# A change to a kernel

A Trainium2 kernel in Tile for eight cores. Each change is traced through the code before it is run; then its result is given, and at the end why.

## The inputs

From the reference program:

~~~python
kernel_name = 'mk_early_fusion_d1_tok_img768_r4_190a8d'
~~~

The reference program's inputs, by name, type and shape, before any split over the cores:

~~~text
x: bfloat16 [32, 3, 96, 96]
txt: bfloat16 [32, 128, 192]
L0_tok_W: bfloat16 [192, 768]
L0_tok_b: bfloat16 [192]
L0_tok_cls_tok: bfloat16 [1, 1, 192]
L0_tok_pos_emb: bfloat16 [1, 37, 192]
L0_attn_W_qkv: bfloat16 [192, 4608]
L0_attn_b_qkv: bfloat16 [4608]
L0_attn_W_proj: bfloat16 [1536, 192]
L0_attn_b_proj: bfloat16 [192]
L0_ffn_gate_w: bfloat16 [8, 192]
L0_ffn_w13: bfloat16 [8, 1024, 192]
L0_ffn_w2: bfloat16 [8, 192, 512]
L0_ffn_norm_w: bfloat16 [8, 192]
~~~

## The kernel

This version passes the check below.

~~~python
import contextlib
import ml_dtypes
import numpy as np
import concourse.bass as bass
import concourse.tile as tile
from concourse import mybir
F32 = mybir.dt.float32
F16 = mybir.dt.float16
BF16 = mybir.dt.bfloat16
AF = mybir.ActivationFunctionType
ALU = mybir.AluOpType
AX = mybir.AxisListType
PSUM = bass.MemoryType.PSUM
DRAM = bass.MemoryType.DRAM
D = 192
T = 165
NI = 37
NX = 128
CAP = 1650.0
ROWS = 8 * T
RSC = float(1.0 / np.sqrt(np.float32(192.0)))
HOLD = 4
def input_shard_spec():
    c8 = ("core_a", "core_b", "hbm")
    return {
        "x": (c8, None, None, None),
        "txt": (c8, None, None),
        "L0_ffn_w13": (c8, None, None),
        "L0_ffn_w2": (c8, None, None),
        "L0_ffn_norm_w": (c8, None),
    }
def kernel(tc, ins, outs):
    nc = tc.nc
    out = outs[0]
    groups = [list(range(8))]
    k = np.arange(128)[:, None]
    m = np.arange(128)[None, :]
    one = np.ones((128, 128))
    selm = np.zeros((128, 4 * NI))
    for c in range(4 * NI):
        selm[c % NI, c] = 1.0
        selm[NI if c % NI == 0 else NI + 1, c] = 1.0
    pmv = np.tile(np.concatenate([np.ones(8), np.zeros(8)])[None, :], (128, 1))
    cst_np = np.concatenate([k == m, k < m, one, (k < NI) * one, (k < 2 * NI) * one, (m >= NI) * one, (m >= 2 * NI) * one,
                             selm, pmv], axis=1).astype(np.float16)
    NCST = cst_np.shape[1]
    cst_d = nc.inline_tensor(cst_np, name="cst16")
    idb_d = nc.inline_tensor(np.eye(128).astype(ml_dtypes.bfloat16), name="cstid")
    with contextlib.ExitStack() as st:
        sm = st.enter_context(tc.tile_pool(name="small", bufs=4))
        cp = st.enter_context(tc.tile_pool(name="const", bufs=1))
        dr = st.enter_context(tc.tile_pool(name="dram", bufs=1, space=DRAM))
        pbig = st.enter_context(tc.tile_pool(name="pbig", bufs=3, space=PSUM))
        pe_ = st.enter_context(tc.tile_pool(name="pe", bufs=2, space=PSUM))
        stw = st.enter_context(contextlib.ExitStack())
        w1 = stw.enter_context(tc.tile_pool(name="work1", bufs=1))
        wk = stw.enter_context(tc.tile_pool(name="work", bufs=2))
        stp = stw.enter_context(contextlib.ExitStack())
        pro = stp.enter_context(tc.tile_pool(name="pro", bufs=1, side="right"))
        def big():
            return pbig.tile([128, 1024], F32, name="big")
        warm = cp.tile([128, 512], BF16, name="warm")
        nc.vector.memset(warm[:], 0.0)
        idb = cp.tile([128, 128], BF16, name="idb")
        nc.sync.dma_start(out=idb[:], in_=idb_d[:, :])
        xs = pro.tile([96, 12, 96], BF16, name="w13d")
        nc.scalar.dma_start(out=xs[:], in_=ins["x"].rearrange("b c y w -> y (b c) w"))
        tokw = pro.tile([128, 1536], BF16, name="w13s")[0:96, :].rearrange("p (i f) -> p i f", i=2)
        nc.sync.dma_start(out=tokw, in_=ins["L0_tok_W"].rearrange("(i e) f -> e i f", e=96))
        txt = pro.tile([NX, 4, D], BF16, name="txt")
        nc.scalar.dma_start(out=txt[:], in_=ins["txt"].rearrange("b t d -> t b d"))
        W = ins["L0_attn_W_qkv"]
        bq = ins["L0_attn_b_qkv"][:].unsqueeze(0)
        wA = [w1.tile([128, 1536], BF16, name=f"wA{c}") for c in range(3)]
        wB = [w1.tile([128, 1536], BF16, name=f"wB{c}") for c in range(3)]
        def wload(c):
            s_ = slice(c * 1536, (c + 1) * 1536)
            nc.sync.dma_start(out=wB[c][0:64, :], in_=W[128:192, s_])
            nc.sync.dma_start(out=wA[c][:], in_=W[0:128, s_])
            nc.gpsimd.dma_start(out=wB[c][127:128, :], in_=bq[:, s_])
        tab = pro.tile([NI + 2, D], BF16, name="tab")
        nc.sync.dma_start(out=tab[0:NI, :], in_=ins["L0_tok_pos_emb"][0])
        nc.scalar.dma_start(out=tab[NI:NI + 1, :], in_=ins["L0_tok_cls_tok"][0])
        nc.scalar.dma_start(out=tab[NI + 1:NI + 2, :], in_=ins["L0_tok_b"][:].unsqueeze(0))
        cst = cp.tile([128, NCST], F16, name="cst")
        nc.sync.dma_start(out=cst[:], in_=cst_d[:, :])
        wload(2)
        wload(1)
        wload(0)
        bproj = w1.tile([128, D], BF16, name="bproj")
        nc.sync.dma_start(out=bproj[:], in_=ins["L0_attn_b_proj"][:].unsqueeze(0).to_broadcast([128, D]))
        w2s = pro.tile([96, 2, 512], BF16, name="w2s")
        nc.sync.dma_start(out=w2s[:], in_=ins["L0_ffn_w2"][0].rearrange("(a p) h -> p a h", p=96))
        nwa = pro.tile([128, 2], BF16, name="nwa")
        nw = ins["L0_ffn_norm_w"][0].unsqueeze(1)
        nc.gpsimd.dma_start(out=nwa[:, 0:1], in_=nw[0:128, :])
        nc.gpsimd.dma_start(out=nwa[0:64, 1:2], in_=nw[128:192, :])
        nc.gpsimd.dma_start(out=nwa[64:128, 1:2], in_=nw[128:192, :])
        gate8 = pro.tile([8, D], BF16, name="gate8")
        nc.gpsimd.dma_start(out=gate8[:], in_=ins["L0_ffn_gate_w"][:, :])
        mhalf = cp.tile([128, 4], F32, name="mhalf")
        nc.vector.memset(mhalf[:], -0.5)
        ebase = cp.tile([128, 4], F32, name="ebase")
        nc.vector.memset(ebase[:], float(np.e))
        pT = w1.tile([96, 2368], BF16, name="pT")[0:48, :].rearrange("p (a b) -> p a b", a=16)
        nc.vector.memset(pT[:, :, 0:4 * NI:NI], 0.0)
        mv1 = cp.tile([128, 6, 2], F32, name="mv1")
        nc.vector.memset(mv1[:], 1.0)
        mv2 = cp.tile([128, 6, 2], F32, name="mv2")
        nc.vector.memset(mv2[:], 1.0)
        a16s = []
        for i in range(2):
            t_ = w1.tile([83, 4, 166], F16, name=f"a16_{i}")
            nc.vector.memset(t_[:, :, 165:166], 0.0)
            a16s.append(t_)
        zT = [cp.tile([128, 3, n_], F16, name=f"zT{n_}") for n_ in (512, 256)]
        nc.gpsimd.memset(zT[0][:, :, 495:512], 0.0)
        nc.gpsimd.memset(zT[1][:, :, 165:256], 0.0)
        idn = cst[:, 0:128]
        selb = pro.tile([NI + 2, 4 * NI], BF16, name="selb")
        def cm_(i, rows, cols):
            return cst[0:rows, i * 128:i * 128 + cols]
        ntok = [NX] * 4 + [3 * NI, NI]
        st.enter_context(tc.manual_schedule(engines={mybir.EngineType.PE, mybir.EngineType.Activation, mybir.EngineType.DVE, mybir.EngineType.Pool}))
        def keep_warm(n):
            wps = big()
            for _ in range(n):
                nc.tensor.matmul(wps[:, 0:512], warm[:, 0:128], warm[:], start=True, stop=True)
        keep_warm(12)
        tr = pro.tile([96, 2, 16, 3, 16], BF16, name="ew1")
        wt = w1.tile([96, 16, D], BF16, name="wp")[0:48]
        xr = pro.tile([96, 4, 6, 48], BF16, name="ew0")
        for b in range(4):
            nc.vector.tensor_copy(xr[:, b].rearrange("y g (c p) -> y g c p", c=3), xs[:, 3 * b:3 * b + 3, :].rearrange("y c (g p) -> y g c p", g=6))
        for i in range(2):
            nc.vector.tensor_copy(tr[:, i], tokw[:, i, :].rearrange("e (c py px) -> e py c px", c=3, py=16))
        def xflip(b, eng):
            pp = pe_.tile([48, 6, 96], BF16, name="pE")
            for gx in range(6):
                nc.tensor.transpose(pp[:, gx, :], xr[:, b, gx, :], idb[0:96, 0:96])
            o0 = b * NI + 1
            eng(pT[:, :, o0:o0 + 36].rearrange("p py (gy gx) -> p py gy gx", gx=6),
                pp[:].rearrange("p gx (gy py) -> p py gy gx", py=16))
        xflip(0, nc.scalar.copy)
        xflip(1, nc.vector.tensor_copy)
        xflip(2, nc.scalar.copy)
        def wflip():
            for i in range(2):
                pp = pbig.tile([48, 16, 128], BF16, name="big")
                for py in range(16):
                    nc.tensor.transpose(pp[:, py, 0:96], tr[:, i, py].rearrange("e c px -> e (c px)"), idb[0:96, 0:96])
                nc.vector.tensor_copy(wt[:, 0:8, i * 96:(i + 1) * 96], pp[:, 0:8, 0:96])
                nc.scalar.copy(wt[:, 8:16, i * 96:(i + 1) * 96], pp[:, 8:16, 0:96])
        hsrc = [txt[:, b, :] for b in range(4)] + [None, None]
        def tokens(i):
            nt = ntok[4 + i]
            c0 = 3 * NI * i
            po = big()
            for c in range(16):
                nc.tensor.matmul(po[0:nt, 0:D], pT[:, c, c0:c0 + nt], wt[:, c, :], start=(c == 0), stop=False)
            nc.tensor.matmul(po[0:nt, 0:D], selb[:, c0:c0 + nt], tab[:], start=False, stop=True)
            h_ = pro.tile([128, D], F32, name=f"himg{i}")
            nc.scalar.copy(h_[0:nt, :], po[0:nt, 0:D])
            hsrc[4 + i] = h_
        def stats(h, nt, mv):
            bs = sm.tile([128, 6], F32, name="bs")
            nc.vector.bn_stats(bs[0:nt, :], h[0:nt, :])
            nc.vector.bn_aggr(mv[0:nt, :], bs[0:nt, :])
        def rsq(dst, src, mu=None, nb=None):
            t_ = sm.tile([128, 4], F32, name="lnt")
            n_ = dst.shape[1]
            nc.gpsimd.tensor_scalar(t_[:, 0:n_], src, 1e-5, None, op0=ALU.add)
            nc.gpsimd.tensor_tensor(dst, t_[:, 0:n_], mhalf[:, 0:n_], op=ALU.pow)
            nc.vector.scalar_tensor_tensor(nb, mu, -1.0, dst, op0=ALU.mult, op1=ALU.mult)
        def hilo(v32, nt, hl):
            nc.vector.tensor_sub(hl[0:nt, 192:256], v32[0:nt, 128:192], hl[0:nt, 128:192])
            nc.vector.tensor_sub(hl[0:nt, 256:384], v32[0:nt, 0:128], hl[0:nt, 0:128])
        def transp(hl, nt):
            pp = pbig.tile([128, 3, 128], F16, name="big")
            for c in range(3):
                nc.tensor.transpose(pp[:, c, 0:nt], hl[0:nt, c * 128:(c + 1) * 128], cm_(0, nt, nt))
            return pp
        hnT = [w1.tile([128, 3, T], F16, name=f"hnT{b}") for b in range(4)]
        hnI = w1.tile([128, 2, 4 * NI], F16, name="hnI")
        hres = [None] * 6
        hls = {}
        def ln1a(i):
            nt = ntok[i]
            h = hsrc[i]
            hn = wk.tile([128, D], F32, name="hn")
            hl = wk.tile([128, 384], F16, name="hl")
            nc.scalar.activation(hl[0:nt, 0:192], h[0:nt, :], AF.Identity, bias=nb1t[0:nt, i:i + 1], scale=rs1[i][0:nt, :])
            nc.vector.tensor_scalar(hn[0:nt, :], h[0:nt, :], mv1[0:nt, i, 0:1], rs1[i][0:nt, :], op0=ALU.subtract, op1=ALU.mult)
            hilo(hn, nt, hl)
            nc.vector.memset(hl[0:nt, 255:256], 1.0)
            hls[i] = hl
        def ln1b(i):
            nt = ntok[i]
            pp = transp(hls[i], nt)
            if i < 4:
                nc.scalar.copy(hnT[i][:, :, NI:T], pp[:, :, 0:nt])
            else:
                c0 = (i - 4) * 3 * NI
                for bl in range(nt // NI):
                    nc.vector.tensor_copy(hnT[(i - 4) * 3 + bl][:, :, 0:NI], pp[:, :, bl * NI:(bl + 1) * NI])
                nc.scalar.copy(hnI[:, :, c0:c0 + nt], pp[:, 0:2, 0:nt])
        def residual(i):
            nt = ntok[i]
            hr = cp.tile([128, D], F32, name=f"hres{i}")
            nc.gpsimd.tensor_tensor(hr[0:nt, :], hsrc[i][0:nt, :], bproj[0:nt, :], op=ALU.add)
            hres[i] = hr
        rs1t = cp.tile([128, 6], F32, name="rs1t")
        nb1t = cp.tile([128, 6], F32, name="nb1t")
        rs1 = [rs1t[:, i:i + 1] for i in range(6)]
        def rsq1(i0, i1):
            rsq(rs1t[:, i0:i1], mv1[:, i0:i1, 1], mv1[:, i0:i1, 0], nb1t[:, i0:i1])
        wpair = [None] * 2
        def dup(c):
            nc.vector.tensor_copy(wB[c][64:127, :], wB[c][0:63, :])
            if c < 2:
                wpair[c] = []
                for i, w_ in enumerate((wA[c], wB[c])):
                    t_ = w1.tile([128, 4, 2, 64], BF16, name=f"wbp{c}{i}")
                    nc.vector.tensor_copy(t_[:].rearrange("p s g d -> p g s d"),
                                          w_[:].rearrange("p (g s d) -> p g s d", g=2, s=4)[:, :, :, 128:192])
                    wpair[c].append(t_)
        vd = [dr.tile([T, 1536], F16, name=f"vd{b}") for b in range(4)]
        vsbs = {}
        def vproj(i, hfs=(0, 1)):
            nt = ntok[i]
            if hfs[0] == 0:
                vsbs[i] = w1.tile([128, 1536], F16, name="vsb")
            vsb = vsbs[i]
            for hf in hfs:
                pv = big()
                for c in range(2):
                    for kt in range(2):
                        lw = hnI[:, kt, (i - 4) * 3 * NI:(i - 4) * 3 * NI + nt] if i >= 4 else hnT[i][:, kt, NI:T]
                        c0 = (hf * 2 + c) * 384
                        nc.tensor.matmul(pv[0:nt, c * 512:c * 512 + 384], lw, (wA, wB)[kt][2][:, c0:c0 + 384], start=(kt == 0), stop=(kt == 1))
                eng = nc.scalar.copy if hf else nc.vector.tensor_copy
                eng(vsb[0:nt, hf * 768:(hf + 1) * 768].rearrange("p (a b) -> p a b", a=2),
                    pv[0:nt, :].rearrange("p (a b) -> p a b", a=2)[:, :, 0:384])
            if hfs[-1] == 0:
                return
            if i < 4:
                nc.sync.dma_start(out=vd[i][NI:T, :], in_=vsb[0:nt, :])
            else:
                for bl in range(nt // NI):
                    nc.sync.dma_start(out=vd[(i - 4) * 3 + bl][0:NI, :], in_=vsb[bl * NI:(bl + 1) * NI, :])
        vt = [None] * 4
        def vload(b):
            rows = vd[b][:].rearrange("t (s d) -> (t s) d", d=D).rearrange("(h r) d -> r h d", r=T)
            v0 = wk.tile([83, 8, D], F16, name="v0")
            v1 = wk.tile([82, 8, D], F16, name="v1")
            nc.sync.dma_start(out=v0[:], in_=rows[0:83])
            nc.sync.dma_start(out=v1[:], in_=rows[83:165])
            vt[b] = (v0, v1)
        def v4(ap, g):
            return ap.rearrange("p (t s) -> p t s", s=8)[:, :, g * 4:g * 4 + 4]
        def qkproj(b, res):
            rhs_h = [hnT[b][:, kt, :] for kt in range(3)]
            qa = [wk.tile([128, ROWS], F16, name=f"qa{i}") for i in range(2)]
            qb = wk.tile([128, ROWS], F16, name="qb")
            ka = [wk.tile([128, ROWS], F16, name=f"ka{i}") for i in range(2)]
            kb = wk.tile([128, ROWS], F16, name="kb")
            res.extend([(qa[0], ka[0]), (qa[0], ka[1]), (qa[1], ka[0]), (qb, kb)])
            pend = []
            def flush():
                for f_ in pend:
                    f_()
                pend.clear()
            def lo_op(out_, pin, hi_):
                pend.append(lambda: nc.vector.tensor_sub(out_, pin, hi_))
            def chunk_a(which, g):
                dst = (qa, ka)[which]
                wk3 = (wA[which], wB[which], wA[which])
                ps = big()
                p4 = ps[:].rearrange("p (s t) -> p s t", s=4)
                for s4 in range(4):
                    c0 = (g * 4 + s4) * D
                    for kt in range(3):
                        nc.tensor.matmul(p4[:, s4, 0:T], wk3[kt][:, c0:c0 + 128], rhs_h[kt], start=(kt == 0), stop=(kt == 2))
                pin = p4[:, :, 0:T].rearrange("p s t -> p t s")
                nc.scalar.activation(v4(dst[0][:], g), pin, AF.Identity)
                flush()
                lo_op(v4(dst[1][:], g), pin, v4(dst[0][:], g))
            def chunk_b(which):
                ps = big()
                p4 = ps[:].rearrange("p (s t) -> p s t", s=4)
                for s4 in range(4):
                    for kt in range(3):
                        lw = wpair[which][kt % 2][:, s4].rearrange("p g d -> p (g d)")
                        nc.tensor.matmul(p4[:, s4, 0:T], lw, rhs_h[kt], start=(kt == 0), stop=(kt == 2))
                hi = (qb, kb)[which]
                flush()
                for g in range(2):
                    pin = p4[g * 64:(g + 1) * 64, :, 0:T].rearrange("p s t -> p t s")
                    (nc.vector.tensor_copy if which and g else nc.scalar.copy)(v4(hi[0:64, :], g), pin)
                    if which == 0:
                        lo_op(v4(qb[64:128, :], g), pin, v4(hi[0:64, :], g))
                if which == 1:
                    nc.gpsimd.tensor_copy(kb[64:128, :], kb[0:64, :])
            chunk_b(1)
            yield
            chunk_a(1, 0)
            yield
            chunk_a(1, 1)
            yield
            chunk_b(0)
            yield
            chunk_a(0, 0)
            yield
            chunk_a(0, 1)
            yield
            flush()
        oT = [None] * 4
        oI = w1.tile([96, 2, 3, 8 * NI], F16, name="oI")
        last_exp = [None]
        class Unit:
            def __init__(self, b, hp, pairs):
                self.b, self.hp, self.pairs = b, hp, pairs
                self.a16 = a16s[hp % 2]
                self.nm = sm.tile([83, 4], F32, name="nm")
                self.ss = sm.tile([83, 4], F32, name="ss")
            def energy(self, ih):
                h = self.hp * 2 + ih
                nm, a16 = self.nm, self.a16
                pE = pe_.tile([83, 2, T], F32, name="pE")
                for j in range(2):
                    q0 = h * T + j * 82
                    for n_, (q_, k_) in enumerate(self.pairs):
                        nc.tensor.matmul(pE[:, j, :], q_[:, q0:q0 + 83], k_[:, h * T:(h + 1) * T], start=(n_ == 0), stop=(n_ == 3))
                nc.vector.tensor_reduce(nm[:, 2 * ih:2 * ih + 2], pE[:], axis=AX.X, op=ALU.max, negate=True)
                for j in range(2):
                    u = 2 * ih + j
                    nc.scalar.activation(a16[:, u, 0:T], pE[:, j, :], AF.Exp, bias=nm[:, u:u + 1], accum_out=self.ss[:, u:u + 1])
            def diag(self):
                rr = sm.tile([83, 4], F32, name="rr")
                nc.vector.reciprocal(rr[:], self.ss[:])
                self.dg = wk.tile([83, 4, 83], F16, name="dg")
                nc.vector.tensor_tensor(self.dg[:], cm_(0, 83, 83).unsqueeze(1).to_broadcast([83, 4, 83]), rr[:].unsqueeze(2).to_broadcast([83, 4, 83]), op=ALU.mult)
            def flip(self):
                pA = big()[0:83, :].rearrange("p (k c) -> p k c", k=2)
                for kt in range(2):
                    for u in range(4):
                        c0 = (u // 2) * T + (u % 2) * 82
                        nc.tensor.matmul(pA[:, kt, c0:c0 + 83], self.a16[:, u, kt * 83:kt * 83 + 83], self.dg[:, u, :], start=True, stop=True)
                self.at = wk.tile([83, 2, 2 * T], F16, name="at")
                nc.scalar.activation(self.at[:], pA[:, :, 0:2 * T], AF.Copy, scale=RSC)
            def av(self):
                b, hp = self.b, self.hp
                pO = big()[0:96, :].rearrange("p (k c) -> p k c", k=2)
                for dh in range(2):
                    for ih in range(2):
                        for kt in range(2):
                            kk = 83 - kt
                            nc.tensor.matmul(pO[:, dh, ih * T:(ih + 1) * T], vt[b][kt][:, hp * 2 + ih, dh * 96:(dh + 1) * 96],
                                             self.at[0:kk, kt, ih * T:(ih + 1) * T], start=(kt == 0), stop=(kt == 1))
                nc.vector.tensor_copy(oT[b][:, :, hp * 2 * T:(hp * 2 + 2) * T], pO[:, :, 0:2 * T])
                if hp == 0 and b < 3:
                    nc.gpsimd.tensor_copy(oI[:, :, b, :], oT[b][:, :, 0:8 * NI])
        slot = {0: 0, 1: 1, 2: 2, 4: 3, 3: 4, 5: 5}
        def proj(i):
            nt = ntok[i]
            pP = big()
            n_ = 0
            for s in range(8):
                for dh in range(2):
                    if i < 4:
                        lw = oT[i][:, dh].rearrange("p (t s) -> p t s", s=8)[:, NI:T, s]
                    elif i == 4:
                        lw = oI[:, dh].rearrange("p b (t s) -> p (b t) s", s=8)[:, :, s]
                    else:
                        lw = oT[3][:, dh].rearrange("p (t s) -> p t s", s=8)[:, 0:NI, s]
                    nc.tensor.matmul(pP[0:nt, 0:D], lw, wp[:, s * 2 + dh, :], start=(n_ == 0), stop=(n_ == 15))
                    n_ += 1
            nc.vector.tensor_add(hres[i][0:nt, :], pP[0:nt, 0:D], hres[i][0:nt, :])
            stats(hres[i], nt, mv2[:, slot[i], :])
        ealls = [cp.tile([128, 8, n_], F16, name=f"eall{n}") for n, n_ in enumerate((1024, 1024, 768))]
        gT = cp.tile([128, 2, 8], BF16, name="gT")
        def experts():
            nwf = pro.tile([128, 2], F32, name="nwf")
            nc.vector.tensor_copy(nwf[:], nwa[:])
            ews = [pro.tile([128, n_], F16, name=f"ew{n}") for n, n_ in enumerate((1024, 1024, 768))]
            for a in range(2):
                ppa = pbig.tile([128, 4, 128], BF16, name="big")
                for c in range(4):
                    nc.tensor.transpose(ppa[:, c, :], w13s[:, a * 4 + c, 0:128], idb[:])
                nc.scalar.activation(ews[0][:, a * 512:(a + 1) * 512], ppa[:].rearrange("p a b -> p (a b)"), AF.Copy, scale=nwf[:, 0:1])
                yield
            pw2 = pbig.tile([128, 4, D], BF16, name="big")
            for j in range(4):
                for a in range(2):
                    nc.tensor.transpose(pw2[:, j, a * 96:(a + 1) * 96], w2s[:, a, j * 128:(j + 1) * 128], idb[0:96, 0:96])
            nc.vector.tensor_copy(ews[2][:], pw2[:].rearrange("p a b -> p (a b)"))
            yield
            w13d = pro.tile([128, 8, 2, 64], BF16, name="w13d")
            for r in range(2):
                nc.gpsimd.tensor_copy(w13d[:, :, r, :], w13s[:, :, 128:192])
            for a in range(2):
                ppb = pbig.tile([128, 4, 128], BF16, name="big")
                for c in range(4):
                    nc.tensor.transpose(ppb[:, c, :], w13d[:, a * 4 + c, :, :].rearrange("p a b -> p (a b)"), idb[:])
                nc.scalar.activation(ews[1][:, a * 512:(a + 1) * 512], ppb[:].rearrange("p a b -> p (a b)"), AF.Copy, scale=nwf[:, 1:2])
                yield
            yield
            for n in (0, 2, 1):
                with tc.collective(replica_groups=groups, shared_outs=[ealls[n][:]], sems=1) as cc:
                    (rs_,) = cc.sems
                    cc.remote_dma_broadcast_einops(ealls[n][:], ews[n][:], remote_sem=rs_, repeat="R p f -> S p R f")
                    cc.wait_inc(rs_, 16, acquire=[ealls[n][:]])
            g8 = pro.tile([8, 2, 128], BF16, name="g8")
            nc.vector.tensor_copy(g8[:, 0, :], gate8[:, 0:128])
            nc.vector.tensor_copy(g8[:, 1, 0:64], gate8[:, 128:192])
            nc.vector.tensor_copy(g8[:, 1, 64:128], gate8[:, 128:192])
            pg = pbig.tile([128, 2, 8], BF16, name="big")
            for a in range(2):
                nc.tensor.transpose(pg[:, a, :], g8[:, a, :], idb[0:8, 0:8])
            nc.vector.tensor_copy(gT[:], pg[:])
        lsc = cp.tile([128, 6], F32, name="lsc")
        zhl = [None] * 6
        sel = cp.tile([128, 6, 8], F16, name="sel")
        wgt = cp.tile([128, 6, 8], F32, name="wgt")
        tiles_of = [(0, 1, 2, 4), (3, 5)]
        def gating(g):
            tl = tiles_of[g]
            n_ = len(tl)
            s0 = slot[tl[0]]
            sl = slice(s0, s0 + n_)
            var = mv2[:, sl, 1]
            rstd = sm.tile([128, 4], F32, name="rstd2")[:, 0:n_]
            nb = sm.tile([128, 4], F32, name="nb2")
            q = sm.tile([128, 4, 4], F32, name="q4")
            q0, q1, q2, q3 = (q[:, c, 0:n_] for c in range(4))
            G = nc.gpsimd
            G.tensor_scalar(q3, var, 1e-5, None, op0=ALU.add)
            G.tensor_tensor(rstd, q3, mhalf[:, 0:n_], op=ALU.pow)
            G.tensor_tensor(q0, rstd, rstd, op=ALU.mult)
            G.tensor_tensor(q0, q0, var, op=ALU.mult)
            G.tensor_scalar(q1, q0, 4.0, 1e-6, op0=ALU.mult, op1=ALU.add)
            G.tensor_tensor(q2, q1, mhalf[:, 0:n_], op=ALU.pow)
            yield
            yield
            yield
            zsc = sm.tile([128, 4], F32, name="zsc")
            nc.vector.scalar_tensor_tensor(zsc[:, 0:n_], q2, 2.0, rstd, op0=ALU.mult, op1=ALU.mult)
            nc.vector.scalar_tensor_tensor(lsc[:, sl], q1, 0.5, q2, op0=ALU.mult, op1=ALU.mult)
            nc.vector.scalar_tensor_tensor(nb[:, 0:n_], mv2[:, sl, 0], -1.0, zsc[:, 0:n_], op0=ALU.mult, op1=ALU.mult)
            for a0 in range(0, n_, 2):
                zz = []
                for a in (a0, a0 + 1):
                    i = tl[a]
                    nt = ntok[i]
                    z = wk.tile([128, D], F32, name="hn")
                    zhl[i] = cp.tile([128, 384], F16, name=f"zhl{i}")
                    nc.scalar.activation(zhl[i][0:nt, 0:192], hres[i][0:nt, :], AF.Identity, bias=nb[0:nt, a:a + 1], scale=zsc[0:nt, a:a + 1])
                    nc.vector.tensor_scalar(z[0:nt, :], hres[i][0:nt, :], mv2[0:nt, s0 + a, 0:1], zsc[0:nt, a:a + 1], op0=ALU.subtract, op1=ALU.mult)
                    zz.append((z, nt, zhl[i]))
                for a_ in zz:
                    hilo(*a_)
                yield
            yield
            if g == 1:
                yield
            for a in range(n_):
                i = tl[a]
                nt = ntok[i]
                pp = transp(zhl[i], nt)
                nc.scalar.copy(zT[g][:, :, a * 128:a * 128 + nt], pp[:, :, 0:nt])
                if a % 2:
                    yield
            if g == 1:
                yield
            pl = big()
            for a in range(n_):
                for kt in range(3):
                    nc.tensor.matmul(pl[:, a * 8:a * 8 + 8], zT[g][:, kt, a * 128:(a + 1) * 128], gT[:, kt % 2, :], start=(kt == 0), stop=(kt == 2))
            yield
            def bc(ap):
                return ap.to_broadcast([128, n_, 8])
            lg = sm.tile([128, 4, 8], F32, name="lg")[:, 0:n_, :]
            nc.vector.tensor_tensor(lg, pl[:, 0:8 * n_].rearrange("p (a e) -> p a e", e=8), bc(lsc[:, sl].unsqueeze(2)), op=ALU.mult)
            m8 = sm.tile([128, 4, 8], F32, name="m8")
            for a in range(n_):
                nc.vector.max(m8[:, a, :], lg[:, a, :])
            nc.vector.tensor_tensor(sel[:, sl, :], lg, bc(m8[:, 0:n_, 1:2]), op=ALU.is_ge)
            dd = sm.tile([128, 4], F32, name="dd")[:, 0:n_]
            nc.vector.tensor_tensor(dd, m8[:, 0:n_, 1], m8[:, 0:n_, 0], op=ALU.subtract)
            ex = sm.tile([128, 4], F32, name="ex")[:, 0:n_]
            if g == 0:
                nc.scalar.activation(ex, dd, AF.Exp)
                last_exp[0] = nc.cur_bb.bb.instructions[-1]
            else:
                nc.gpsimd.tensor_tensor(ex, ebase[:, 0:n_], dd, op=ALU.pow)
            yield
            if g == 1:
                yield
                counts()
                yield
                positions()
                yield
            is1 = sm.tile([128, 4, 8], F32, name="is1")[:, 0:n_, :]
            nc.vector.tensor_tensor(is1, lg, bc(m8[:, 0:n_, 0:1]), op=ALU.is_ge)
            w1_ = sm.tile([128, 4], F32, name="w1")[:, 0:n_]
            w2_ = sm.tile([128, 4], F32, name="w2")[:, 0:n_]
            nc.vector.tensor_scalar(w1_, ex, 1.0, None, op0=ALU.add)
            nc.vector.reciprocal(w1_, w1_)
            nc.vector.tensor_tensor(w2_, w1_, ex, op=ALU.mult)
            nc.vector.tensor_tensor(w1_, w1_, w2_, op=ALU.subtract)
            nc.vector.tensor_tensor(is1, is1, bc(w1_.unsqueeze(2)), op=ALU.mult)
            wg = wgt[:, sl, :]
            nc.vector.tensor_tensor(wg, sel[:, sl, :], bc(w2_.unsqueeze(2)), op=ALU.mult)
            nc.vector.tensor_tensor(wg, wg, is1, op=ALU.add)
            yield
        order = [0, 1, 2, 4, 3, 5]
        cnt = cp.tile([128, 8], F32, name="cnt")
        call = cp.tile([128, 8, 8], F32, name="call")
        posl = cp.tile([128, 6, 8], F32, name="posl")
        msk = cp.tile([128, 8], F32, name="msk")
        cw = cp.tile([128, 6, 8], F32, name="cw")
        pid = nc.vector.partition_id()
        nc.vector.tensor_copy(msk[:], cst[:, bass.ds(NCST - 8 - pid, 8)])
        def counts():
            pc = big()
            for n_, i in enumerate(order):
                nc.tensor.matmul(pc[:, 0:8], cm_(2, ntok[i], 128), sel[0:ntok[i], slot[i], :], start=(n_ == 0), stop=(n_ == 5))
            nc.vector.tensor_copy(cnt[:], pc[:, 0:8])
            with tc.collective(replica_groups=groups, shared_outs=[call[:]], sems=1) as cc:
                (rs_,) = cc.sems
                cc.remote_dma_broadcast_einops(call[:], cnt[:], remote_sem=rs_, repeat="R p f -> S p R f")
                cc.wait_inc(rs_, 16, acquire=[call[:]])
        def positions():
            pl_ = big()
            for i in order:
                if i < 3:
                    terms = [(2, b2) for b2 in range(i)] + [(1, i), ((3, 4, 2)[i], 4)]
                elif i == 4:
                    terms = [(5, 0), (6, 1), (1, 4)]
                elif i == 3:
                    terms = [(2, 0), (2, 1), (2, 2), (2, 4), (2, 5), (1, 3)]
                else:
                    terms = [(2, 0), (2, 1), (2, 2), (2, 4), (1, 5)]
                sl = slot[i] * 8
                for n_, (ci, src) in enumerate(terms):
                    kk = ntok[src]
                    nc.tensor.matmul(pl_[:, sl:sl + 8], cm_(ci, kk, 128), sel[0:kk, slot[src], :], start=(n_ == 0), stop=(n_ == len(terms) - 1))
            nc.vector.tensor_copy(posl[:], pl_[:, 0:48].rearrange("p (a e) -> p a e", e=8))
        def combine_weights():
            cmk = cp.tile([128, 8, 8], F32, name="cmk")
            nc.vector.tensor_mul(cmk[:], call[:], msk[:].unsqueeze(2).to_broadcast([128, 8, 8]))
            off = cp.tile([128, 8], F32, name="off")
            nc.vector.tensor_reduce(off[:], cmk[:].rearrange("p r e -> p e r"), axis=AX.X, op=ALU.add)
            nc.vector.tensor_tensor(posl[:], posl[:], off[:].unsqueeze(1).to_broadcast([128, 6, 8]), op=ALU.add)
            nc.vector.scalar_tensor_tensor(cw[:], posl[:], CAP, wgt[:], op0=ALU.is_lt, op1=ALU.mult)
            sx = cp.tile([128, 6], F32, name="sx")
            nc.vector.tensor_reduce(sx[:], cw[:], axis=AX.X, op=ALU.add)
            nc.vector.tensor_tensor(sx[:], sx[:], lsc[:], op=ALU.mult)
            for i in order:
                nt = ntok[i]
                nc.vector.scalar_tensor_tensor(hres[i][0:nt, :], zhl[i][0:nt, 0:192], sx[0:nt, slot[i]:slot[i] + 1], hres[i][0:nt, :], op0=ALU.mult, op1=ALU.add)
        def step(*gens):
            for g_ in gens:
                next(g_, None)
        stats(hsrc[0], 128, mv1[:, 0, :])
        wflip()
        rsq1(0, 1)
        nc.vector.tensor_copy(selb[:], cst[0:NI + 2, 896:896 + 4 * NI])
        ln1a(0)
        ln1b(0)
        tokens(0)
        wp = w1.tile([96, 16, D], BF16, name="wp")
        nc.sync.dma_start(out=wp[:], in_=ins["L0_attn_W_proj"].rearrange("(a p) d -> p a d", p=96))
        w13s = pro.tile([128, 8, D], BF16, name="w13s")
        nc.sync.dma_start(out=w13s[:], in_=ins["L0_ffn_w13"][0].rearrange("(a p) d -> p a d", p=128))
        dup(2)
        for i in range(1, 4):
            stats(hsrc[i], 128, mv1[:, i, :])
        vproj(0, (0,))
        stats(hsrc[4], ntok[4], mv1[:, 4, :])
        rsq1(4, 5)
        ln1a(4)
        vproj(0, (1,))
        keep_warm(4)
        dup(1)
        ln1b(4)
        dup(0)
        rsq1(1, 4)
        allpairs = [[], [], [], []]
        for _ in qkproj(0, allpairs[0]):
            pass
        ln1a(1)
        vproj(4)
        vload(0)
        ln1b(1)
        xflip(3, nc.scalar.copy)
        ex_ = experts()
        gate0 = gating(0)
        gate1 = gating(1)
        prev = None
        for b in range(4):
            oT[b] = wk.tile([96, 2, ROWS], F16, name="oT")
            nq = qkproj(b + 1, allpairs[b + 1]) if b < 3 else None
            for hp in range(4):
                un = Unit(b, hp, allpairs[b])
                un.energy(0)
                if b < 3:
                    if hp == 0:
                        vproj(b + 1, (0,))
                    else:
                        step(nq)
                if prev is not None:
                    prev.flip()
                un.energy(1)
                if b < 3:
                    if hp == 0:
                        residual(b)
                        vproj(b + 1, (1,))
                        vload(b + 1) if b < 2 else None
                    else:
                        step(nq)
                elif hp >= 2:
                    step(gate0)
                un.diag()
                if prev is not None:
                    prev.av()
                if b == 3:
                    if hp == 0:
                        residual(4)
                        residual(3)
                        residual(5)
                        proj(2)
                        proj(4)
                    step(gate0)
                elif hp == 1 and b > 0:
                    proj(b - 1)
                if b == 0:
                    if hp == 1:
                        tokens(1)
                    elif hp == 2:
                        stats(hsrc[5], NI, mv1[:, 5, :])
                        rsq1(5, 6)
                        ln1a(2)
                    elif hp == 3:
                        ln1b(2)
                if b == 1:
                    if hp == 2:
                        ln1a(3)
                        ln1a(5)
                    elif hp == 3:
                        ln1b(3)
                        ln1b(5)
                if (b == 0 and hp > 0) or b == 1:
                    step(ex_)
                if b == 2 and hp == 1:
                    vproj(5)
                    vload(3)
                prev = un
            if nq is not None:
                for _ in nq:
                    pass
        step(ex_)
        stp.close()
        fp = st.enter_context(tc.tile_pool(name="ffn", bufs=2, side="right", reuse_waits="tile"))
        f1 = st.enter_context(tc.tile_pool(name="ffn1", bufs=1, side="right", reuse_waits="tile"))
        ov = out.rearrange("(r b) t d -> b t r d", b=4)
        mines = []
        held_ops = []
        def accumulate(g, e, a0, src):
            tl = tiles_of[g]
            for a in (a0, a0 + 1):
                i = tl[a]
                nt = ntok[i]
                dst = hres[i][0:nt, :] if e < 7 else mines[g][0:nt, a, :]
                nc.vector.scalar_tensor_tensor(dst, src[0:nt, a - a0, :], cw[0:nt, slot[i], e:e + 1], hres[i][0:nt, :], op0=ALU.mult, op1=ALU.add)
        acc2 = {}
        def held_add(g, e, a0, src):
            tl = tiles_of[g]
            for a in (a0, a0 + 1):
                i = tl[a]
                nt = ntok[i]
                sc = cw[0:nt, slot[i], e:e + 1]
                if e == 0:
                    acc2[i] = f1.tile([128, D], F32, name=f"acc{i}")
                    nc.scalar.activation(acc2[i][0:nt, :], src[0:nt, a - a0, :], AF.Copy, scale=sc)
                else:
                    tm = fp.tile([128, D], F32, name="tm")
                    nc.scalar.activation(tm[0:nt, :], src[0:nt, a - a0, :], AF.Copy, scale=sc)
                    nc.gpsimd.tensor_tensor(acc2[i][0:nt, :], acc2[i][0:nt, :], tm[0:nt, :], op=ALU.add)
        def gu_step(g, e, j, act):
            N = (495, 165)[g]
            ps = big()
            for gu in range(2):
                for kt in range(2):
                    c0 = gu * 512 + j * 128
                    nc.tensor.matmul(ps[:, gu * 512:gu * 512 + N], ealls[kt][:, e, c0:c0 + 128], zT[g][:, kt, 0:N], start=(kt == 0), stop=(kt == 1))
            sg = fp.tile([128, N], F16, name="sg")
            nc.scalar.activation(sg[:], ps[:, 0:N], AF.Silu)
            nc.vector.tensor_mul(act[:, j, :], sg[:], ps[:, 512:512 + N])
        def down(g, e, act):
            tl = tiles_of[g]
            nl = len(tl)
            for a0 in range(0, nl, 2):
                pm_ = pe_.tile([128, 2, D], F32, name="pE")
                for a in (a0, a0 + 1):
                    nt = ntok[tl[a]]
                    for j in range(4):
                        nc.tensor.matmul(pm_[0:nt, a - a0, :], act[:, j, a * 128:a * 128 + nt], ealls[2][:, e, j * D:(j + 1) * D], start=(j == 0), stop=(j == 3))
                if g == 0 and e < HOLD:
                    m16 = f1.tile([128, 2, D], F16, name=f"m16_{e}_{a0}")
                    if a0 + 2 == nl:
                        nt = ntok[tl[a0 + 1]]
                        nc.scalar.copy(m16[:, 0, :], pm_[:, 0, :])
                        nc.scalar.copy(m16[0:nt, 1, :], pm_[0:nt, 1, :])
                    else:
                        nc.scalar.copy(m16[:], pm_[:])
                    held_ops.append((g, e, a0, m16))
                else:
                    accumulate(g, e, a0, pm_)
        every = [None, None]
        def gather(g):
            nl = len(tiles_of[g])
            with tc.collective(replica_groups=groups, shared_outs=[every[g][:]], sems=1) as cc:
                (rs_,) = cc.sems
                cc.remote_dma_broadcast_einops(every[g][:].rearrange("p r a d -> p r (a d)"), mines[g][:].rearrange("p a d -> p (a d)"), remote_sem=rs_, repeat="R p f -> S p R f")
                cc.wait_inc(rs_, 16, acquire=[every[g][:]])
            for bl in range(nl - 1):
                b = 3 * g + bl
                nc.sync.dma_start(out=ov[b, NI:T], in_=every[g][:, :, bl, :])
                nc.sync.dma_start(out=ov[b, 0:NI], in_=every[g][bl * NI:(bl + 1) * NI, :, nl - 1, :])
        def ffn():
            last = None
            for g in range(2):
                for e in range(8):
                    act = fp.tile([128, 4, (495, 165)[g]], F16, name="act")
                    for j in range(4):
                        gu_step(g, e, j, act)
                        if j == 1 and last is not None:
                            down(*last)
                            if last[:2] == (0, 7):
                                gather(0)
                        if g == 0 and e == HOLD and j == 0:
                            combine_weights()
                        if g == 0 and e >= HOLD and held_ops and (e, j) > (HOLD, 0):
                            held_add(*held_ops.pop(0))
                        if g == 0 and e == 7 and j == 2:
                            for i in tiles_of[0]:
                                nt = ntok[i]
                                nc.vector.tensor_add(hres[i][0:nt, :], hres[i][0:nt, :], acc2[i][0:nt, :])
                        yield
                    last = (g, e, act)
            down(*last)
            gather(1)
        while True:
            try:
                next(gate0)
            except StopIteration:
                break
        prev.flip()
        ffn_ = ffn()
        step(ffn_, ffn_)
        prev.av()
        step(ffn_)
        proj(5)
        proj(3)
        step(ffn_, gate1)
        for n_ in range(12):
            step(ffn_, gate1)
        for _ in gate1:
            pass
        stw.close()
        f2 = st.enter_context(tc.tile_pool(name="ffn2", bufs=1))
        for g2 in range(2):
            nl2 = len(tiles_of[g2])
            mines.append(f2.tile([128, nl2, D], BF16, name=f"mine{g2}"))
            nc.gpsimd.memset(mines[g2][:, nl2 - 1, :], 0.0)
            every[g2] = f2.tile([128, 8, nl2, D], BF16, name=f"every{g2}")
        for _ in ffn_:
            pass
~~~

## The check

Each version is built for the chip and then run in the instruction-level simulator with its race detector on. The run must end, and the outputs must be finite and agree with the reference within bounds. A version can fail by a data race, a semaphore race, a deadlock, NaN or inf, wrong values, a read of memory that it has not written, or a refusal by the build. The simulator fills memory that was never written with NaN and refuses most reads of bytes that still belong to an earlier tile. Tile gives a tile its slot at its first write; tiles of one tag take their slots in the order in which the code first writes them, while other ready work may be reordered; a deadlock over slots is found when the kernel is built.

## Change 1, to the kernel above

~~~diff
--- before.py
+++ after.py
@@ -258,6 +258,7 @@
             vt[b] = (v0, v1)
         def v4(ap, g):
             return ap.rearrange("p (t s) -> p t s", s=8)[:, :, g * 4:g * 4 + 4]
+        pend = []
         def qkproj(b, res):
             rhs_h = [hnT[b][:, kt, :] for kt in range(3)]
             qa = [wk.tile([128, ROWS], F16, name=f"qa{i}") for i in range(2)]
@@ -265,7 +266,6 @@
             ka = [wk.tile([128, ROWS], F16, name=f"ka{i}") for i in range(2)]
             kb = wk.tile([128, ROWS], F16, name="kb")
             res.extend([(qa[0], ka[0]), (qa[0], ka[1]), (qa[1], ka[0]), (qb, kb)])
-            pend = []
             def flush():
                 for f_ in pend:
                     f_()
@@ -312,8 +312,8 @@
             chunk_a(0, 0)
             yield
             chunk_a(0, 1)
-            yield
             flush()
+            yield
         oT = [None] * 4
         oI = w1.tile([96, 2, 3, 8 * NI], F16, name="oI")
         last_exp = [None]
@@ -339,7 +339,7 @@
                 rr = sm.tile([83, 4], F32, name="rr")
                 nc.vector.reciprocal(rr[:], self.ss[:])
                 self.dg = wk.tile([83, 4, 83], F16, name="dg")
-                nc.vector.tensor_tensor(self.dg[:], cm_(0, 83, 83).unsqueeze(1).to_broadcast([83, 4, 83]), rr[:].unsqueeze(2).to_broadcast([83, 4, 83]), op=ALU.mult)
+                nc.gpsimd.tensor_tensor(self.dg[:], cm_(0, 83, 83).unsqueeze(1).to_broadcast([83, 4, 83]), rr[:].unsqueeze(2).to_broadcast([83, 4, 83]), op=ALU.mult)
             def flip(self):
                 pA = big()[0:83, :].rearrange("p (k c) -> p k c", k=2)
                 for kt in range(2):
@@ -567,8 +567,8 @@
         rsq1(0, 1)
         nc.vector.tensor_copy(selb[:], cst[0:NI + 2, 896:896 + 4 * NI])
         ln1a(0)
+        tokens(0)
         ln1b(0)
-        tokens(0)
         wp = w1.tile([96, 16, D], BF16, name="wp")
         nc.sync.dma_start(out=wp[:], in_=ins["L0_attn_W_proj"].rearrange("(a p) d -> p a d", p=96))
         w13s = pro.tile([128, 8, D], BF16, name="w13s")
@@ -611,14 +611,20 @@
                         step(nq)
                 if prev is not None:
                     prev.flip()
+                if b == 3 and hp == 3:
+                    step(gate0)
                 un.energy(1)
                 if b < 3:
                     if hp == 0:
                         residual(b)
+                    if hp == 3:
+                        step(nq)
                         vproj(b + 1, (1,))
-                        vload(b + 1) if b < 2 else None
+                        vload(b + 1)
                     else:
                         step(nq)
+                elif hp == 1:
+                    step(gate0, gate0)
                 elif hp >= 2:
                     step(gate0)
                 un.diag()
@@ -632,33 +638,33 @@
                         proj(2)
                         proj(4)
                     step(gate0)
+                    if hp == 2:
+                        step(gate0)
                 elif hp == 1 and b > 0:
                     proj(b - 1)
                 if b == 0:
                     if hp == 1:
                         tokens(1)
                     elif hp == 2:
+                        ln1a(2)
                         stats(hsrc[5], NI, mv1[:, 5, :])
                         rsq1(5, 6)
-                        ln1a(2)
                     elif hp == 3:
                         ln1b(2)
                 if b == 1:
-                    if hp == 2:
+                    if hp == 0:
+                        ln1a(5)
+                    elif hp == 1:
+                        ln1b(5)
+                    elif hp == 2:
                         ln1a(3)
-                        ln1a(5)
                     elif hp == 3:
                         ln1b(3)
-                        ln1b(5)
                 if (b == 0 and hp > 0) or b == 1:
                     step(ex_)
                 if b == 2 and hp == 1:
                     vproj(5)
-                    vload(3)
                 prev = un
-            if nq is not None:
-                for _ in nq:
-                    pass
         step(ex_)
         stp.close()
         fp = st.enter_context(tc.tile_pool(name="ffn", bufs=2, side="right", reuse_waits="tile"))
@@ -756,9 +762,10 @@
                 next(gate0)
             except StopIteration:
                 break
+        ffn_ = ffn()
+        step(ffn_)
         prev.flip()
-        ffn_ = ffn()
-        step(ffn_, ffn_)
+        step(ffn_)
         prev.av()
         step(ffn_)
         proj(5)
~~~

### Trace

1. The diff, hunk by hunk.
- `pend = []` moves out of `qkproj`: one list shared by all four generators.
- `flush()` moves before the last `yield` of `qkproj`; it touches `qa[1]` and the last `pE`-free `big` tile.
- `diag` makes `dg` on `nc.gpsimd`: `cst`, `rr`, `dg`.
- `tokens(0)` goes before `ln1b(0)`: tag `big`, `pT`, `wt`, `himg0`, `hnT[0]`.
- Main loop: a `step(gate0)` before `energy(1)` at b=3, hp=3. `vproj(b + 1, (1,))` and `vload(b + 1)` move from hp=0 to hp=3. `step(nq)` is added at hp=0. More `gate0` steps at b=3. Tag `vsb` (pool `w1`, bufs=1), tags `v0`, `v1`, `qa`, `ka`, `qb`, `kb`.
- `ln1a`/`ln1b` for tiles 2, 5 and 3 are reordered: tags `hn`, `hl`.
- `vload(3)` after `vproj(5)` and the draining loop over `nq` are removed.
- One `step(ffn_)` goes before `prev.flip()`.

2. Does every `qkproj` generator finish without the drain loop? It has six yields. For b=0, hp=0 gives one step (`chunk_b(1)`). hp=1 gives two (`chunk_a(1, 0)`, `chunk_a(1, 1)`). hp=2 gives two (`chunk_b(0)`, `chunk_a(0, 0)`). hp=3 gives `chunk_a(0, 1)` with `flush()` on the first step and exhaustion on the second. b=1 and b=2 are the same. All work is emitted by the first step at hp=3, so `allpairs[b+1]` is complete before the next `energy(0)`.

3. Can the shared `pend` mix two batches? The generator of b+2 starts at hp=0 of the next trip, and the list was cleared by the moved `flush()` at hp=3. The prologue generator for batch 0 runs to its end before the loop. The list is empty at each hand-over. Closed.

4. `chunk_b(1)` now runs at hp=0. It reads all of `hnT[b+1]`. For batch 1, `ln1b(1)` and `ln1b(4)` are before the loop. For batch 2, `ln1b(2)` is at b=0, hp=3. For batch 3, `ln1b(5)` is at b=1, hp=1 and `ln1b(3)` at b=1, hp=3, before b=2, hp=0. The two-deep `kb` slot it takes at b=1 was batch 0's, last read by `Unit(0, 3).energy(1)`, emitted earlier. Closed.

5. `dg` on GpSimd: `cst` is F16 in SBUF, `rr` F32 in SBUF, `dg` F16 in SBUF. No PSUM operand, so the Trainium skill's PSUM rule that GpSimd has no access is kept. Tile adds the wait between DVE's `reciprocal` and the multiply, and between the multiply and `flip`'s matmuls.

6. `tokens(0)` before `ln1b(0)`: it reads `pT` columns 0 to 110, made by the `memset` of `pT` and `xflip` 0 to 2, plus `wt`, `selb` and `tab`, all emitted before. The later `wp` tile takes the `wp` slot after `tokens(0)` still. `ln1b(0)` uses only `hls[0]`, held in one of two `hl` slots, with no new `hl` between. Closed.

7. Reordered LNs: `rsq1(5, 6)` is at b=0, hp=2, before `ln1a(5)` at b=1, hp=0. `tokens(1)` is at b=0, hp=1. `ln1a(2)` needs only `rsq1(1, 4)`. Each `ln1a` is followed by its own `ln1b` before the next `ln1a`. Closed.

8. Now `vsb`. `vproj` creates it by `if hfs[0] == 0: vsbs[i] = w1.tile([128, 1536], F16, name="vsb")`, in a pool with `bufs=1`, so there is a single slot. After the change a tile is open from hp=0 (first half written) until hp=3 (second half and the DMA to `vd`). Does any other `vproj` start inside that span?
- b=0: `vproj(1)` spans hp=0 to hp=3. `vproj(0)` and `vproj(4)` were finished before the loop. None inside.
- b=1: `vproj(2)`, none inside.
- b=2: `vproj(3, (0,))` at hp=0, `vproj(3, (1,))` at hp=3. The unchanged lines `if b == 2 and hp == 1:` / `vproj(5)` lie inside. `vproj(5)` has the default `hfs=(0, 1)` and creates a second `vsb`.

9. Following b=2. At hp=0 the DVE copy with `hf` = 0 writes columns 0 to 767 of `vsbs[3]`, giving it the slot. At hp=1 `vproj(5)` emits its DVE copy into `vsbs[5]`, rows 0:37. That first write needs the slot, so it needs the release of `vsbs[3]`, which depends on all its accessors. Those include the ScalarE copy `vsb[0:nt, 768:1536]` and `nc.sync.dma_start(out=vd[i][NI:T, :], in_=vsb[0:nt, :])`, both emitted at hp=3.

10. Could hp=3's copy get ahead of the blocked write? `tc.manual_schedule` names PE, Activation, DVE and Pool, so those keep code order. DVE halts at the hp=1 copy into `vsbs[5]`. At hp=2, `Unit(2, 2).energy(0)` needs the DVE `tensor_reduce` into `nm`, behind that copy; ScalarE's `AF.Exp` waits for `nm`. The ScalarE copy of `vproj(3, (1,))` is behind that Exp in ScalarE order. Even nearer, the ScalarE copy of `vproj(5)` with `hf` = 1 writes the same new tile and precedes the hp=3 copy. The cycle is: `vsbs[5]` write, release of `vsbs[3]`, hp=3 ScalarE copy, ScalarE order behind `vproj(5)`, slot. It does not depend on timing. In the kernel before the change both halves of `vproj(3)` were at hp=0, so the slot was free by hp=1.

11. `gate0`: b=3 gives 1, 3, 3 and 3 steps, ten in all. `proj(2)` and `proj(4)` precede the first; `gT` is emitted by the seventh `ex_` step, at b=1, hp=3, before the logits on the ninth. The `pl` tile is read on the tenth step with only one further `big` request (in `av`) between. The early `step(ffn_)` follows the end of `gate0`, so `zT[0]` is complete. `vload(3)` at b=2, hp=3 follows `vproj(3, (1,))` and `vproj(5)`. No further finding.

12. The one fault is a certain slot cycle on the single `vsb` slot at b=2, between `vproj(3)` and `vproj(5)`. Neither new data order nor values are reached, since a deadlock over slots is found when the kernel is built. The forecast is a deadlock.

Verdict before the run: it deadlocks (chance of passing: 3 in 100).

### Result

The version deadlocked.

~~~text
concourse.bass_interp.DeadlockException: Deadlock detected!
Tile vsb_1500 (needed by I-1506, InstTensorCopy from kernel.py::242) is waiting for a slot of tag 'vsb' (without tag= or offset=, a tile's tag is its name) of pool 'work1' (bufs=1); all of that tag's slots are held by vsb_1330.
Tile big_1528 (needed by I-1529, InstMatmult from kernel.py::294) is waiting for a slot of tag 'big' (without tag= or offset=, a tile's tag is its name) of pool 'pbig' (bufs=3); all of that tag's slots are held by big_1449, big_1501, big_1507.
If the tiles on a line above must be live at the same time, raise bufs= for their tag or give some of them another tag.
Core 0, ins I-1513, InstDMACopy from kernel.py::250 deadlocked waiting for instruction I-1506, InstTensorCopy from kernel.py::242 to complete in instruction I-1513
Core 0, ins I-1513, InstDMACopy from kernel.py::250 deadlocked waiting for instruction I-1512, InstTensorCopy from kernel.py::242 to complete in instruction I-1513
Core 0, ins I-1525, InstTensorReduce from kernel.py::334 deadlocked waiting for instruction I-1506, InstTensorCopy from kernel.py::242 to start in instruction I-1525
Core 0, ins I-1526, InstActivation from kernel.py::337 deadlocked waiting for instruction I-1525, InstTensorReduce from kernel.py::334 to complete in instruction I-1526
Core 0, ins I-1526, InstActivation from kernel.py::337 deadlocked waiting for instruction I-1512, InstTensorCopy from kernel.py::242 to start in instruction I-1526
Core 0, ins I-1527, InstActivation from kernel.py::337 deadlocked waiting for instruction I-1525, InstTensorReduce from kernel.py::334 to complete in instruction I-1527
Core 0, ins I-1527, InstActivation from kernel.py::337 deadlocked waiting for instruction I-1526, InstActivation from kernel.py::337 to start in instruction I-1527
Core 0, ins I-1530, InstMatmult from kernel.py::294 deadlocked waiting for instruction I-1529, InstMatmult from kernel.py::294 to start in instruction I-1530
[cut]
~~~

## Trying a fix

Steps 8 to 10 found this: vsb_1500 is `vsbs[5]`, first written by I-1506; vsb_1330 is `vsbs[3]`, half filled. I-1513 and reduce I-1525 wait behind I-1506. `vproj(5)` must leave that span yet precede `vload(3)`; the end of b=1, after `vproj(2, (1,))`, keeps the split.

~~~diff
--- before.py
+++ after.py
@@ -663,5 +663,5 @@
                 if (b == 0 and hp > 0) or b == 1:
                     step(ex_)
-                if b == 2 and hp == 1:
+                if b == 1 and hp == 3:
                     vproj(5)
                 prev = un
~~~

Tag `vsb` is now opened and closed in turn by `vproj(2)`, `vproj(5)` and `vproj(3)`, so one slot serves. `ln1b(5)` at b=1, hp=1 has filled `hnI`, and the rows reach `vd[3]` before `vload(3)`. The moved `flush()` leaves no `big` tile pending there, so the two `pv` tiles fit. `big_1528` was only stuck behind the same cycle. What remains is a second fault hidden by the deadlock, in the `gate0`, `dg` or early `ffn_` order; the recount finds none. Chance of passing: 87 in 100.

The patched version passed the check.

The run confirms that moving `vproj(5)` out of the open `vsb` span ends the deadlock, and shows no second fault behind it; the patched version was not run on a chip. The patch cures the fault for the check. It gives up only the place of `vproj(5)` at b=2, hp=1. By the same reading, just before `vproj(b + 1, (0,))` at b=2, hp=0 would also do; that place was not run. The run tested the kept hunks together, none alone.

## Why change 1 failed

The rule, from the message and Tile: a tag with bufs=1 serves one live tile, and its slot frees only after the last accessor. When code order puts that accessor behind another tile's first write, on engines kept in code order, and the accessor has to wait for that write or for work held up by it, no timing helps. In the first kernel both halves of `vproj(3)` were emitted at b=2, hp=0, before `vproj(5)`, and that protected these lines.

On a chip. The build stops while the instructions are being ordered, so no program exists and nothing reaches a chip.

The trace in hindsight. The trace's forecast was right. Step 8 laid the `vproj` calls against the hp=0 to hp=3 span, step 9 named the release, and step 10 showed that ScalarE and DVE order close the cycle; these three decided it and hold. Recounted and confirmed: seven `step(nq)` calls per trip against six yields, ten `gate0` steps at b=3 before the final drain, seven `ex_` steps through b=1. The patched version keeps the other edits and passes, which settles for this check the doubts about the shared `pend`, GpSimd `dg` and the reordered LNs. The trace did not name the message's `big` line, a consequence of the stall.

To carry over. When one call that allocates a tile is split so that its halves lie far apart, list every other first write of that tag between them against `bufs`, then check whether the in-order engines let the closing half be reached.
